# A change to a kernel

A Trainium2 kernel in raw Bass. Each change is traced through the code before it is run; then its result is given, and at the end why.

## The inputs

The reference program's inputs, by name, type and shape:

~~~text
x: float32 [8, 128, 256]
ctx_2048: float32 [8, 128, 256]
L0_attn_Wq: float32 [2048, 256]
L0_attn_Wk: float32 [512, 256]
L0_attn_Wv: float32 [512, 256]
L0_attn_Wo: float32 [256, 2048]
L0_xattn_ssm_kernel: float32 [16, 256]
L0_xattn_D: float32 [16]
L0_ffn_W_gate: float32 [16, 256]
L0_ffn_W_qkv: float32 [768, 256]
~~~

## The kernel

This version passes the check below. Parts that the changes do not touch are left out, as marked.

~~~python
import concourse.bass as bass
from concourse import mybir
from contextlib import ExitStack
FP32 = mybir.dt.float32
BF16 = mybir.dt.bfloat16
FP32R = mybir.dt.float32r
ALU = mybir.AluOpType
ACT = mybir.ActivationFunctionType
AX = mybir.AxisListType
P = 128
NB = 8
D = 256
C = D // P
NG = 4
HG = 4
NH = NG * HG
NS = 2
BH = NB // NS
TOK = BH * P
UNITS = NG * NS
XH = 16
HD = 8
NPAIR = HD * (HD + 1) // 2
PAIR_AT = [sum(HD - e for e in range(d)) for d in range(HD)]
FH = 16
FD = 16
FB = P // FD
FC = 4
CW = FC * FD
YW = 32
GROUP = 32
EPS = 1e-5
CONV = 4
COLS = ["K", "Q0", "Q1", "Q2", "Q3", "V"]
FRONT = ["K", "Q0", "Q1", "Q2", "Q3", "V", "C0"]
BODY = ["K", "Q0", "Q1", "Q2", "Q3", "C1", "C2", "C3", "C0", "V"]
LAST = ["C1", "C2", "C3"]
ROPED = ["K", "Q0", "Q1", "Q2", "Q3"]
def decoder_kernel(nc, xt_d, x_d, wqkv_d, wo_d, toep_d, dcoef_d, ctx_d, wf_d, cos_d, sin_d, ident_d,
                   anti_d, causal_d, ties_d, out_d):
    ctx = ExitStack()
    with ctx:
        def sb(name, shape, dt=FP32):
            return ctx.enter_context(nc.sbuf_tensor(name, shape, dt))
        def sem(name):
            return ctx.enter_context(nc.semaphore(name))
# ... lines 47 to 73 left out
        rot = sb("rot", [P, 2, TOK])
# ... lines 75 to 80 left out
        prob = sb("prob", [P, 2, HG * P])
        probT = sb("probT", [P, 2, HG * P])
        head_hi = sb("head_hi", [P, 2, HG * P], FP32R)
        head_lo = sb("head_lo", [P, 2, HG * P], FP32R)
# ... lines 85 to 117 left out
        bank = [ctx.enter_context(nc.psum_tensor(f"bank{i}", [P, 512], FP32)) for i in range(8)]
        proj_bank = [bank[0], bank[1]]
        score_bank = [bank[2], bank[3]]
        probT_bank, headT_bank = bank[4], bank[5]
        acc_bank = [bank[6], bank[7]]
        front_bank = dict(zip(FRONT, [bank[0], bank[1], bank[6], bank[7], bank[4], bank[0], bank[1]]))
# ... lines 124 to 160 left out
        norm_done = sem("norm_done")
        pt_done = sem("pt_done")
        ptcopy_done = sem("ptcopy_done")
        pv_done = sem("pv_done")
        head_hi_done = sem("head_hi_done")
        head_lo_done = sem("head_lo_done")
# ... lines 167 to 171 left out
        x1T_done = sem("x1T_done")
        qmix_done = sem("qmix_done")
        prod_done = sem("prod_done")
        near_done = sem("near_done")
        mixT_done = sem("mixT_done")
        mix_done = sem("mix_done")
# ... lines 178 to 207 left out
        def proj_count(u, i):
            return len(FRONT) + len(BODY) * u + i + 1
        def item_bank(i):
            return proj_bank[(len(FRONT) + i) % 2]
        def rope_count(u_next, name):
            return len(ROPED) * u_next + ROPED.index(name) + 1
        def rope_parity(j_next, name):
            return (len(ROPED) * j_next + ROPED.index(name)) % 2
        def two_back(eng, done, n, k):
            if k >= 2:
                eng.wait_ge(done, 4 * n + k - 1)
        def at_least(eng, done, n, back):
            if not (isinstance(n, int) and n < back):
                eng.wait_ge(done, n - back + 1)
        block = ctx.enter_context(nc.Block())
        def phase_a(eng, unit):
            for v in range(NG - 1):
                unit(v, 0, True, True)
                unit(v, 1, True, True)
            unit(NG - 1, 0, True, False)
            unit(NG - 1, 1, False, False)
        NEAR, FAR = range(0, HD // 2), range(HD // 2, HD)
        CLOSE, NEXT, LEFT, WIDE = range(0, 2), range(2, 3), range(3, 6), range(6, HD)
        def pair_products(eng, b, j, distances):
            q = qmix[:, j, :].rearrange("p (a i) -> p a i", i=HD)
            pr = prod[:, j, :, :, :].rearrange("p a j i -> p a (j i)")
            y = y36[:, b, :, :, :].rearrange("p c h n -> p (c h) n")
            for d in distances:
                at, n = PAIR_AT[d], HD - d
                last = eng.tensor_tensor(pr[:, :, d * HD:d * HD + (n - 1) * (HD + 1) + 1:HD + 1],
                                         y[:, :, at:at + n], q[:, :, 0:n], ALU.mult)
                if d:
                    last = eng.tensor_tensor(pr[:, :, d:d + (n - 1) * (HD + 1) + 1:HD + 1],
                                             y[:, :, at:at + n], q[:, :, d:HD], ALU.mult)
            return last
        @block.sync
        def _(sp):
            def load_toep(u, j):
                if not (isinstance(u, int) and u <= 1):
                    sp.wait_ge(proj_done, proj_count(u - 2, BODY.index("C3")))
                sp.dma_start(toep[:, j, :, :], toep_d[:, bass.ds(2 * u, 2), :]).then_inc(in_toep[j], 16)
# ... lines 249 to 276 left out
        def _(pe):
# ... lines 278 to 288 left out
            def v_turn(u_next, out):
                pe.wait_ge(vT_done, u_next + 1)
                for b in range(BH):
                    last = pe.transpose(out[:, b * P:(b + 1) * P], vT[:, b * P:(b + 1) * P], ident[:, :])
                last.then_inc(v_turned, 1)
            def conv(j, i, bank_out):
                hh, lb = i // 2, i % 2
                out = bank_out[:, 0:NB * NPAIR]
                for m in range(lb + 1):
                    tap = (lb - m) * P
                    last = pe.matmul(out, toep[:, j, hh, tap:tap + P],
                                     kv[:, j, m, hh * NB:(hh + 1) * NB, :],
                                     start=(m == 0), stop=(m == lb))
                last.then_inc(proj_done, 1)
            def scores(u, j, k):
                if k == 0:
                    pe.wait_ge(rope_done, len(ROPED) * (u + 1))
                if isinstance(u, int) and 4 * u + k < 2:
                    pass
                else:
                    pe.wait_ge(exp_done, 4 * u + k - 1)
                for h in range(HG):
# ... lines 311 to 330 left out
            def bank_free(u, items, i):
                if i >= 2:
                    name, un = items[i - 2], u + 1
                else:
                    name, un = BODY[len(BODY) - 2 + i], u
                if name == "V":
                    pe.wait_ge(v_done, un + 1)
                elif name == "C0":
                    pe.wait_ge(conv_done, CONV * un + 1)
                elif name[0] == "C":
                    pe.wait_ge(conv_done, CONV * u + int(name[1]) + 1)
                else:
                    pe.wait_ge(cos_done, rope_count(un, name))
            def unit(v, j, has_next, has_more):
                u = 2 * v + j
                items = BODY if has_next else LAST
                def item(name):
                    if name not in items:
                        return
                    i = items.index(name)
                    bank_free(u, items, i)
                    if name == "C0":
                        pe.wait_ge(kv_done, u + 2)
                        pe.wait_ge(toep_done, u + 2)
                        conv(1 - j, 0, item_bank(i))
                    elif name[0] == "C":
                        conv(j, int(name[1]), item_bank(i))
                    else:
                        if name == "K" and j == 0:
                            pe.wait_ge(x_lo_done, 2)
                        if name in ("K", "Q2") and j == 1:
                            pe.wait_ge(w_lo_done, 2 * v + (3 if name == "K" else 4))
                        project(1 - j, name, item_bank(i))
                def turn(k):
                    t = 4 * u + k
                    pe.wait_ge(norm_done, t + 1)
                    if k:
                        pe.wait_ge(ptcopy_done, t)
                    for h in range(HG):
                        last = pe.transpose(probT_bank[:, h * P:(h + 1) * P],
                                            prob[:, k % 2, h * P:(h + 1) * P], ident[:, :])
                    last.then_inc(pt_done, 1)
                def values(k):
                    t = 4 * u + k
                    if k == 0:
                        pe.wait_ge(v_done, u + 1)
                    pe.wait_ge(ptcopy_done, t + 1)
                    if k:
                        pe.wait_ge(head_lo_done, t)
                    pe.matmul(headT_bank[:, :], v_tok[:, j, k * P:(k + 1) * P], probT[:, k % 2, :],
                              start=True, stop=True).then_inc(pv_done, 1)
                def output(k):
                    t = 4 * u + k
                    if k == 0:
                        pe.wait_ge(wo_lo_done, v + 1)
                    pe.wait_ge(head_lo_done, t + 1)
                    for h in range(HG):
                        for n, (hp, wp) in enumerate(((head_hi, wo_hi), (head_hi, wo_lo),
                                                      (head_lo, wo_hi))):
                            last = pe.matmul(acc_bank[k // 2][:, (k % 2) * D:(k % 2 + 1) * D],
                                             hp[:, k % 2, h * P:(h + 1) * P], wp[:, 4 * v + h, :],
                                             start=(h + n == 0), stop=(h == HG - 1 and n == 2))
                    last.then_inc(wo_done, 1)
                if not has_next:
                    item("C1")
                    turn(0)
                    item("C2")
                    item("C3")
                    scores(u, j, 2)
                    values(0)
                    turn(1)
                    pe.wait_ge(conv_done, CONV * UNITS)
                    x1_turn(0, 0)
                    scores(u, j, 3)
                    x1_turn(1, 1)
                    output(0)
                    values(1)
                    turn(2)
                    output(1)
                    values(2)
                    turn(3)
                    mix_turn(0, 0)
                    pe.wait_ge(in_ffn, 48)
                    values(3)
                    x2_turn(0, 0)
                    gate_project(0, 0)
                    pe.wait_ge(acc_done, 2 * UNITS - 1)
                    kv_project(0, 0, 0)
                    kv_project(0, 0, 1)
                    output(2)
                    query_project(0, 0)
                    x1_turn(2, 0)
                    output(3)
                    return
                item("K")
                turn(0)
                item("Q0")
                values(0)
                item("Q1")
                scores(u, j, 2)
                output(0)
                item("Q2")
                turn(1)
                item("Q3")
                values(1)
                item("C1")
                scores(u, j, 3)
                output(1)
                item("C2")
                turn(2)
                item("C3")
                values(2)
                scores(u + 1, 1 - j, 0)
                item("C0")
                turn(3)
                output(2)
                values(3)
                item("V")
                scores(u + 1, 1 - j, 1)
                v_turn(u + 1, item_bank(BODY.index("V")))
                output(3)
            def x1_turn(b, j):
                pe.wait_ge(ln1[4], b + 1)
                if b in (1, 3):
                    pe.wait_ge(qmix_done, b)
                elif b:
                    pe.wait_ge(x2copy_done, max(1, b - 2))
                for c in range(C):
                    last = pe.transpose(mix_bank[:, c * P:(c + 1) * P], x[:, b, c * P:(c + 1) * P],
                                        ident[:, :])
                last.then_inc(x1T_done, 1)
            def mix_turn(b, j):
                pe.wait_ge(mixT_done, b + 1)
                pe.wait_ge(qmix_done, min(b + 3, NB) if b else 2)
                for c in range(C):
                    last = pe.transpose(mix_bank[:, c * P:(c + 1) * P], mixT[:, j, c * P:(c + 1) * P],
                                        ident[:, :])
                last.then_inc(mix_done, 1)
            def x2_turn(b, j):
                pe.wait_ge(ln2[5], b + 1)
                for c in range(C):
                    last = pe.transpose(mix_bank[:, c * P:(c + 1) * P], x[:, b, c * P:(c + 1) * P],
                                        ident[:, :])
                last.then_inc(x2T_done, 1)
            def gate_project(b, j):
                pe.wait_ge(x2copy_done, b + 1)
                at_least(pe, kblock_done, b, 1)
                for c in range(C):
                    last = pe.matmul(tf_bank[:, D:D + FH], x2T[:, j, c * P:(c + 1) * P],
                                     wf[:, c, 3 * D:3 * D + FH], start=(c == 0), stop=(c == C - 1))
                last.then_inc(gate_mm_done, 1)
            def kv_project(b, j, c):
                if c == 0:
                    at_least(pe, masked_done, b, 1)
                    at_least(pe, ynorm_done, b, 3)
                last = pe.matmul(kvf_bank[:, :], x2T[:, j, c * P:(c + 1) * P], wf[:, c, D:3 * D],
                                 start=(c == 0), stop=(c == C - 1))
                if c == C - 1:
                    last.then_inc(kvf_done, 1)
            def query_project(b, j):
                pe.wait_ge(gate_done, b + 1)
                for n in range(C):
                    for c in range(C):
                        last = pe.matmul(tf_bank[:, n * P:(n + 1) * P], wf[:, c, n * P:(n + 1) * P],
                                         x2T[:, j, c * P:(c + 1) * P], start=(c == 0), stop=(c == C - 1))
                last.then_inc(qT_done, 1)
            def key_turn(b):
                pe.wait_ge(krep_done, b + 1)
                pe.wait_ge(qf_done, b + 1)
                for e in range(2):
                    last = pe.transpose(tf_bank[:, e * P:(e + 1) * P], krep[:, e * P:(e + 1) * P], ident[:, :])
                last.then_inc(ksT_done, 1)
            def fscores(b, j, pair):
                if pair == 0:
                    pe.wait_ge(kblock_done, b + 1)
                if 4 * b + 2 * pair > 1:
                    pe.wait_ge(fexp_done, 4 * b + 2 * pair - 1)
                both = (2 * pair, 2 * pair + 1)
                bank_of = [fscore_bank[(4 * b + c) % 3] for c in range(FC)]
                for c in both:
                    pe.matmul(bank_of[c][:, :].rearrange("p (h k) -> p h k", k=P), identb[:, :],
                              causal[:, :].unsqueeze(1).to_broadcast([P, 4, P]), start=True, stop=False)
                for n in range(C):
                    for c in both:
                        rows = slice(c * GROUP, (c + 1) * GROUP)
                        last = pe.matmul(bank_of[c][:, n * D:(n + 1) * D], qf[rows, j, n, :],
                                         kblock[rows, j, :], start=False, stop=(n == C - 1),
                                         tile_position=(c * GROUP, 0))
                        if n == C - 1:
                            last.then_inc(fscores_done, 1)
            def fturn(b, c):
                pe.wait_ge(fexp_done, 4 * b + c + 1)
                at_least(pe, fptcopy_done, 4 * b + c, 1)
                for h in range(4):
                    last = pe.transpose(fprobT_bank[:, h * P:(h + 1) * P],
                                        prob[:, c % 2, h * P:(h + 1) * P], ident[:, :])
                last.then_inc(fpt_done, 1)
            def fvalues(b, c):
                pe.wait_ge(fptcopy_done, 4 * b + c + 1)
                if c == 0:
                    pe.wait_ge(vext_done, b + 1)
                    at_least(pe, yT_copied, b, 1)
                for h in range(4):
                    last = pe.matmul(y_bank[h * YW:(h + 1) * YW, c * P:(c + 1) * P], vext[:, b, :],
                                     probT[:, c % 2, h * P:(h + 1) * P], start=True, stop=True,
                                     tile_position=(0, h * YW))
                if c == FC - 1:
                    last.then_inc(yT_done, 1)
            def y_turn(b):
                pe.wait_ge(yT_copied, b + 1)
                pe.wait_ge(masked_done, min(b + 3, NB))
                at_least(pe, ynorm_done, b, 1)
                for c in range(FC):
                    last = pe.transpose(kvf_bank[:, c * P:(c + 1) * P], yT[:, c * P:(c + 1) * P],
                                        ident[:, :])
                last.then_inc(y_done, 1)
            phase_a(pe, unit)
            key_turn(0)
            x1_turn(3, 1)
            pe.wait_ge(mask_done, 1)
            fscores(0, 0, 0)
            mix_turn(1, 1)
            fscores(0, 0, 1)
            x2_turn(1, 1)
            gate_project(1, 1)
            pe.wait_ge(acc_done, 2 * UNITS)
            kv_project(1, 1, 0)
            def seq(i):
                if 0 <= i < NB:
                    fturn(i, 0)
                if 1 <= i + 1 < NB:
                    kv_project(i + 1, (i + 1) % 2, 1)
                    query_project(i + 1, (i + 1) % 2)
                if 0 <= i - 1 < NB:
                    fvalues(i - 1, 3)
                if i == 0:
                    x1_turn(4, 0)
                if 2 <= i + 2 < NB:
                    mix_turn(i + 2, i % 2)
                if 0 <= i < NB:
                    fturn(i, 1)
                if 1 <= i + 1 < NB:
                    key_turn(i + 1)
                if 0 <= i < NB:
                    fvalues(i, 0)
                if 0 <= i - 1 < NB:
                    y_turn(i - 1)
                if 1 <= i + 1 < NB:
                    fscores(i + 1, (i + 1) % 2, 0)
                if 2 <= i + 2 < NB:
                    x2_turn(i + 2, i % 2)
                if 0 <= i < NB:
                    fturn(i, 2)
                    fvalues(i, 1)
                if 2 <= i + 2 < NB:
                    gate_project(i + 2, i % 2)
                if 5 <= i + 5 < NB:
                    x1_turn(i + 5, (i + 1) % 2)
                if 2 <= i + 2 < NB:
                    kv_project(i + 2, i % 2, 0)
                if 0 <= i < NB:
                    fturn(i, 3)
                    fvalues(i, 2)
                if 1 <= i + 1 < NB:
                    fscores(i + 1, (i + 1) % 2, 1)
            for i in range(NB + 1):
                seq(i)
        @block.scalar
        def _(act):
            act.dma_start(w_raw[:, :, 0:3 * P], wqkv_d[:, 0, :, 0:3 * P]).then_inc(in_w_first, 16)
            act.dma_start(w_raw[:, :, 3 * P:], wqkv_d[:, 0, :, 3 * P:]).then_inc(in_w, 16)
            def split_w(g, part, uses):
                if g == 0 and part == 0:
                    act.wait_ge(in_w_first, 16)
                elif g == 0 or part == 0:
                    act.wait_ge(in_w, 16 * g + 16)
                if uses is not None:
                    act.wait_ge(proj_done, uses)
                cols = slice(part * 3 * P, (part + 1) * 3 * P)
                act.copy(w_hi[:, :, cols], w_raw[:, :, cols]).then_inc(w_hi_done, 1)
            def split_wo(g):
                act.wait_ge(in_wo, 16 * g + 16)
                act.copy(wo_hi[:, bass.ds(HG * g, HG), :], wo_raw[:, :, :]).then_inc(wo_hi_done, 1)
            act.wait_ge(in_xt, 16)
            act.copy(x_hi[:, 0, :, :], x_raw[:, :, :]).then_inc(x_hi_done, 1)
            split_w(0, 0, None)
            split_w(0, 1, None)
            def rotate(u_next, j_next, name, bank_in, count):
                r, par = rope_count(u_next, name), rope_parity(j_next, name)
                act.wait_ge(proj_done, count)
                if not (isinstance(r, int) and r <= 2):
                    act.wait_ge(sin_done, r - 2)
                H2 = P // 2
                act.copy(rot[0:H2, par, :], bank_in[H2:P, :])
                act.copy(rot[H2:P, par, :], bank_in[0:H2, :]).then_inc(rot_done, 1)
            def copy_vT(bank_in, count):
                act.wait_ge(proj_done, count)
                act.copy(vT[:, :], bank_in[:, :]).then_inc(vT_done, 1)
            def copy_v(u_next, j_next, bank_in):
                act.wait_ge(v_turned, u_next + 1)
                act.copy(v_tok[:, j_next, :], bank_in[:, :]).then_inc(v_done, 1)
            def conv_copy(j, i, h, bank_in, count):
                act.wait_ge(proj_done, count)
                act.copy(y36[:, :, i % 2, h, :],
                         bank_in[:, 0:NB * NPAIR].rearrange("p (b n) -> p b n", b=NB)
                         ).then_inc(conv_done, 1)
            def exps(u, k):
                t = 4 * u + k
                act.wait_ge(max_done, t + 1)
                if not (isinstance(t, int) and t < 2):
                    act.wait_ge(pt_done, t - 1)
                for h in range(HG):
                    last = act.activation(prob[:, k % 2, h * P:(h + 1) * P],
                                          score_bank[k % 2][:, h * P:(h + 1) * P], ACT.Exp,
                                          bias=neg_max[:, k % 2, h:h + 1],
                                          accum_out=den[:, k % 2, h:h + 1])
                last.then_inc(exp_done, 1)
            for n, name in enumerate(ROPED):
                rotate(0, 0, name, front_bank[name], n + 1)
            act.wait_ge(in_xt, 32)
            act.copy(x_hi[:, 1, :, :], x_raw[:, :, :]).then_inc(x_hi_done, 1)
            copy_vT(front_bank["V"], FRONT.index("V") + 1)
            copy_v(0, 0, front_bank["V"])
            exps(0, 0)
            conv_copy(0, 0, 0, front_bank["C0"], FRONT.index("C0") + 1)
            split_wo(0)
            exps(0, 1)
            def unit(v, j, has_next, has_more):
                u = 2 * v + j
                items = BODY if has_next else LAST
                def item(name):
                    if name not in items:
                        return
                    at = items.index(name)
                    if name == "V":
                        copy_vT(item_bank(at), proj_count(u, at))
                    elif name == "C0":
                        conv_copy(1 - j, 0, 4 * v + 2 * j + 2, item_bank(at), proj_count(u, at))
                    elif name[0] == "C":
                        i = int(name[1])
                        conv_copy(j, i, 4 * v + 2 * j + i // 2, item_bank(at), proj_count(u, at))
                    else:
                        rotate(u + 1, j + 1, name, item_bank(at), proj_count(u, at))
                def head_copy(k):
                    t = 4 * u + k
                    act.wait_ge(pv_done, t + 1)
                    two_back(act, wo_done, u, k)
                    act.copy(head_hi[:, k % 2, :], headT_bank[:, :]).then_inc(head_hi_done, 1)
                if not has_next:
                    item("C1")
                    item("C2")
                    item("C3")
                    head_copy(0)
                    mix_query(0, 0)
                    exps(u, 2)
                    exps(u, 3)
                    head_copy(1)
                    mix_query(1, 1)
                    head_copy(2)
                    x2_copy(0, 0)
                    head_copy(3)
                    return
                item("K")
                item("Q0")
                head_copy(0)
                item("Q1")
                exps(u, 2)
                item("Q2")
                item("Q3")
                head_copy(1)
                item("C1")
                exps(u, 3)
                item("C2")
                if j == 0 and has_more:
                    split_w(v + 1, 0, proj_count(u, BODY.index("Q1")))
                item("C3")
                head_copy(2)
                exps(u + 1, 0)
                item("C0")
                if j == 1:
                    split_wo(v + 1)
                head_copy(3)
                item("V")
                if j == 0 and has_more:
                    split_w(v + 1, 1, proj_count(u, BODY.index("V")))
                copy_v(u + 1, 1 - j, item_bank(BODY.index("V")))
                exps(u + 1, 1)
            def mix_query(b, j):
                act.wait_ge(x1T_done, b + 1)
                at_least(act, prod_done, b, 2)
                act.copy(qmix[:, j, :], mix_bank[:, 0:D]).then_inc(qmix_done, 1)
            def x2_copy(b, j):
                act.wait_ge(x2T_done, b + 1)
                act.copy(x2T[:, j, :], mix_bank[:, 0:D]).then_inc(x2copy_done, 1)
            def gate_copy(b):
                act.wait_ge(gate_mm_done, b + 1)
                at_least(act, chosen_done, b, 1)
                act.mul(gate[:, :], tf_bank[:, D:D + FH], -1.0).then_inc(gate_done, 1)
            def query_copy(b, j):
                act.wait_ge(qT_done, b + 1)
                act.mul(w_raw[:, j, 0:D], tf_bank[:, 0:D], FD ** -0.5).then_inc(qf_done, 1)
            def gate_exp(b):
                act.wait_ge(gneg_done, b + 1)
                at_least(act, gprob_done, b, 1)
                act.activation(gexp[:, :], gate[:, :], ACT.Exp, bias=gneg[:, 0:1], scale=-1.0,
                               accum_out=gsum[:, 0:1]).then_inc(gexp_done, 1)
            def key_copy(b, j):
                act.wait_ge(ksT_done, b + 1)
                act.copy(kblock[:, j, :], tf_bank[:, 0:D]).then_inc(kblock_done, 1)
            def values_in(b):
                act.wait_ge(shared_done, b + 1)
                act.wait_ge(gprob_done, b + 1)
                act.wait_ge(const_set, 1)
                act.activation(vext[:, b, 0:FD], kv_shared[:, 1, :], ACT.Copy,
                               scale=gprob[:, 0:1]).then_inc(vext_done, 1)
            def fexps(b, c):
                act.wait_ge(fmax_done, 4 * b + c + 1)
                at_least(act, fpt_done, 4 * b + c, 2)
                scored = fscore_bank[(4 * b + c) % 3]
                for h in range(4):
                    last = act.activation(prob[:, c % 2, h * P:(h + 1) * P], scored[:, h * P:(h + 1) * P],
                                          ACT.Exp, bias=fneg_max[:, c, h:h + 1])
                last.then_inc(fexp_done, 1)
            def fprob_copy(b, c):
                act.wait_ge(fpt_done, 4 * b + c + 1)
                act.copy(probT[:, c % 2, :], fprobT_bank[:, :]).then_inc(fptcopy_done, 1)
            def yT_copy(b):
                act.wait_ge(yT_done, b + 1)
                at_least(act, y_done, b, 1)
                act.copy(yT, y_bank[:, :]).then_inc(yT_copied, 1)
            phase_a(act, unit)
            gate_copy(0)
            gate_exp(0)
            query_copy(0, 0)
            mix_query(2, 0)
            values_in(0)
            key_copy(0, 0)
            mix_query(3, 1)
            fexps(0, 0)
            def seq(i):
                if 1 <= i + 1 < NB:
                    x2_copy(i + 1, (i + 1) % 2)
                if 0 <= i - 1 < NB:
                    fprob_copy(i - 1, 2)
                if 1 <= i < NB:
                    fexps(i, 0)
                if 5 <= i + 4 < NB:
                    mix_query(i + 4, i % 2)
                if 1 <= i + 1 < NB:
                    gate_copy(i + 1)
                if 0 <= i - 1 < NB:
                    fprob_copy(i - 1, 3)
                if 0 <= i < NB:
                    fexps(i, 1)
                if 1 <= i + 1 < NB:
                    gate_exp(i + 1)
                if 0 <= i < NB:
                    fprob_copy(i, 0)
                if i == 0:
                    mix_query(4, 0)
                if 0 <= i < NB:
                    fexps(i, 2)
                if 1 <= i + 1 < NB:
                    query_copy(i + 1, (i + 1) % 2)
                if 0 <= i - 1 < NB:
                    yT_copy(i - 1)
                if 1 <= i + 1 < NB:
                    values_in(i + 1)
                    key_copy(i + 1, (i + 1) % 2)
                if 0 <= i < NB:
                    fprob_copy(i, 1)
                    fexps(i, 3)
            for i in range(NB + 1):
                seq(i)
        @block.vector
        def _(dve):
            def take_cos(u_next, j_next, name, bank_in):
                r, par = rope_count(u_next, name), rope_parity(j_next, name)
                dve.wait_ge(rot_done, r)
                if not (isinstance(r, int) and r <= 2):
                    dve.wait_ge(rope_done, r - 2)
                dve.tensor_tensor(t_cos[:, par, :].rearrange("p (b t) -> p b t", b=BH),
                                  bank_in[:, :].rearrange("p (b t) -> p b t", b=BH),
                                  cos[:, :].unsqueeze(1).to_broadcast([P, BH, P]),
                                  ALU.mult).then_inc(cos_done, 1)
            def add_sin(u_next, j_next, name):
                r, par = rope_count(u_next, name), rope_parity(j_next, name)
                if name == "K":
                    dst = k_rope[:, j_next % 2, :]
                else:
                    dst = q_rope[:, j_next % 2, int(name[1]), :]
                dve.wait_ge(cos_done, r)
                dve.wait_ge(sin_done, r)
                dve.tensor_tensor(dst, t_cos[:, par, :], t_sin[:, par, :], ALU.add
                                  ).then_inc(rope_done, 1)
# ... lines 826 to 829 left out
            def split_lo(lo, raw, hi, hi_ready, count, done):
                dve.wait_ge(hi_ready, count)
                dve.tensor_tensor(lo, raw, hi.bitcast(FP32), ALU.subtract).then_inc(done, 1)
            def split_w(g, part):
                cols = slice(part * 3 * P, (part + 1) * 3 * P)
                split_lo(w_lo[:, :, cols], w_raw[:, :, cols], w_hi[:, :, cols], w_hi_done,
                         2 * g + part + 1, w_lo_done)
            def add_skip(u, j):
                dve.wait_ge(in_toep[j], 8 * (u - j) + 16)
                for hh in range(2):
                    last = dve.scalar_tensor_tensor(toep[:, j, hh, 0:P], anti[:, :],
                                                    dcoef[:, bass.ds(2 * u + hh, 1)],
                                                    toep[:, j, hh, 0:P], ALU.mult, ALU.add)
                last.then_inc(toep_done, 1)
# ... lines 844 to 854 left out
            def row_max(u, k):
                t = 4 * u + k
                dve.wait_ge(scores_done, t + 1)
                dve.tensor_reduce(neg_max[:, k % 2, :],
                                  score_bank[k % 2][:, :].rearrange("p (h k) -> p h k", h=HG),
                                  axis=AX.X, op=ALU.max, negate=True).then_inc(max_done, 1)
            def invert(u, k):
                t = 4 * u + k
                dve.wait_ge(exp_done, t + 1)
                dve.reciprocal(rden[:, k % 2, :], den[:, k % 2, :]).then_inc(rden_done, 1)
# ... lines 865 to 868 left out
            invert(0, 1)
            def accumulate(u, j, a):
                dve.wait_ge(wo_done, 4 * u + 2 * a + 2)
                if a == 0:
                    dve.wait_ge(in_x, 16)
                own = x[:, j * BH + 2 * a:j * BH + 2 * a + 2, :]
                dve.tensor_tensor(own, acc_bank[a][:, :].rearrange("p (b n) -> p b n", b=2), own,
                                  ALU.add).then_inc(acc_done, 1)
            def unit(v, j, has_next, has_more):
                u = 2 * v + j
                def cos_item(name):
                    take_cos(u + 1, j + 1, name, item_bank(BODY.index(name)))
                def add_item(name):
                    add_sin(u + 1, j + 1, name)
                def prob_copy(k):
                    t = 4 * u + k
                    dve.wait_ge(pt_done, t + 1)
                    two_back(dve, pv_done, u, k)
                    dve.tensor_copy(probT[:, k % 2, :], probT_bank[:, :]).then_inc(ptcopy_done, 1)
                def head_low(k):
                    t = 4 * u + k
                    dve.wait_ge(head_hi_done, t + 1)
                    dve.tensor_tensor(head_lo[:, k % 2, :], headT_bank[:, :],
                                      head_hi[:, k % 2, :].bitcast(FP32), ALU.subtract
                                      ).then_inc(head_lo_done, 1)
                if not has_next:
                    first_stats(0)
                    prob_copy(0)
                    row_max(u, 2)
                    first_apply(0, 0)
                    first_apply(1, 1)
                    prob_copy(1)
                    head_low(0)
                    row_max(u, 3)
                    invert(u, 2)
                    dve.wait_ge(conv_done, CONV * UNITS)
                    dve.wait_ge(qmix_done, 1)
                    pair_products(dve, 0, 0, CLOSE)
                    invert(u, 3)
                    head_low(1)
                    prob_copy(2)
                    pair_products(dve, 0, 0, NEXT).then_inc(near_done, 1)
                    dve.wait_ge(near_done, 1)
                    mix_sum(0, 0)
                    prob_copy(3)
                    add_mix(0, 0)
                    norm_stats(0, ln2, 0, x[:, 0, :])
                    norm_aggr(0, ln2, 0)
                    norm_eps(0, ln2, 0)
                    head_low(2)
                    second_apply(0, 0)
                    accumulate(u, j, 0)
                    dve.wait_ge(in_ffn, 48)
                    dve.tensor_copy(causal[:, :], causal_raw[:, :])
                    dve.tensor_copy(identb[:, :], ident[:, :]).then_inc(mask_done, 1)
                    first_apply(2, 0)
                    head_low(3)
                    gating(0)
                    return
                prob_copy(0)
                cos_item("K")
                add_item("K")
                head_low(0)
                cos_item("Q0")
                add_item("Q0")
                row_max(u, 2)
                cos_item("Q1")
                add_item("Q1")
                invert(u, 2)
                prob_copy(1)
                add_skip(u + 1, 1 - j)
                cos_item("Q2")
                add_item("Q2")
                head_low(1)
                cos_item("Q3")
                add_item("Q3")
                row_max(u, 3)
                accumulate(u, j, 0)
                prob_copy(2)
                invert(u, 3)
                if j == 0 and has_more:
                    split_w(v + 1, 0)
                head_low(2)
                row_max(u + 1, 0)
                prob_copy(3)
                invert(u + 1, 0)
                head_low(3)
                if j == 0 and has_more:
                    split_w(v + 1, 1)
                row_max(u + 1, 1)
                accumulate(u, j, 1)
                invert(u + 1, 1)
            def first_stats(s):
                dve.wait_ge(acc_done, 2 * (UNITS - 1 + s))
                for i in range(BH):
                    last = dve.bn_stats(stats[:, i, :], x[:, s * BH + i, :])
                last.then_inc(ln1[0], 1)
                dve.wait_ge(ln1[0], s + 1)
                for i in range(BH):
                    last = dve.bn_aggr(mean_var1[:, s * BH + i, :], stats[:, i, :])
                last.then_inc(ln1[1], 1)
                dve.wait_ge(ln1[1], s + 1)
                dve.tensor_scalar(var_eps1[:, s * BH:(s + 1) * BH], mean_var1[:, s * BH:(s + 1) * BH, 1],
                                  EPS, None, ALU.add).then_inc(ln1[2], 1)
            def first_apply(b, j):
                dve.wait_ge(ln1[3], b // BH + 1 if isinstance(b, int) else NS)
                dve.tensor_scalar(x[:, b, :], x[:, b, :], mean_var1[:, b, 0:1], rstd1[:, bass.ds(b, 1)],
                                  ALU.subtract, ALU.mult).then_inc(ln1[4], 1)
            def norm_stats(n, ln, b, src):
                dve.wait_ge(ln[0], b + 1)
                dve.bn_stats(stats_of[n][:, :], src).then_inc(ln[1], 1)
            def norm_aggr(n, ln, b):
                dve.wait_ge(ln[1], b + 1)
                dve.memset(carrier[:, n:n + 1], 0.0)
                dve.bn_aggr(mean_var_of[n][:, :], stats_of[n][:, :]).then_inc(ln[2], 1)
            def norm_eps(n, ln, b):
                dve.wait_ge(ln[2], b + 1)
                dve.tensor_scalar(var_eps_of[n][:, :], mean_var_of[n][:, 1:2], EPS, None, ALU.add
                                  ).then_inc(ln[3], 1)
            def norm_apply(n, ln, b, src, out):
                dve.wait_ge(ln[4], b + 1)
                dve.tensor_scalar(out, src, mean_var_of[n][:, 0:1], rstd_of[n][:, 0:1],
                                  ALU.subtract, ALU.mult).then_inc(ln[5], 1)
            def second_apply(b, j):
                norm_apply(0, ln2, b, x[:, b, :], x[:, b, :])
            def mix_sum(b, j):
                dve.wait_ge(prod_done, b + 1)
                at_least(dve, mix_done, b, 2)
                dve.tensor_reduce(mixT[:, j, :], prod[:, j, :, :, :], axis=AX.X, op=ALU.add
                                  ).then_inc(mixT_done, 1)
            def add_mix(b, j):
                dve.wait_ge(mix_done, b + 1)
                dve.wait_ge(ln1[4], b + 1)
                dve.tensor_tensor(x[:, b, :], mix_bank[:, 0:D], x[:, b, :], ALU.add).then_inc(ln2[0], 1)
            def mix_norm(b, j):
                add_mix(b, j)
                norm_stats(0, ln2, b, x[:, b, :])
                norm_aggr(0, ln2, b)
                norm_eps(0, ln2, b)
                second_apply(b, j)
            def gating(b):
                dve.wait_ge(gate_done, b + 1)
                at_least(dve, gexp_done, b, 1)
                dve.tensor_reduce(gneg[:, 0:1], gate[:, :], axis=AX.X, op=ALU.min).then_inc(gneg_done, 1)
                dve.wait_ge(gneg_done, b + 1)
                dve.scalar_tensor_tensor(gscore[:, :], gate[:, :], gneg[:, 0:1], ties[:, :],
                                         ALU.is_equal, ALU.mult).then_inc(gscore_done, 1)
                dve.wait_ge(gscore_done, b + 1)
                dve.tensor_reduce(gbest[:, 0:1], gscore[:, :], axis=AX.X, op=ALU.max
                                  ).then_inc(gbest_done, 1)
                dve.wait_ge(gbest_done, b + 1)
                dve.tensor_scalar(chosen[:, :], gscore[:, :], gbest[:, 0:1], None, ALU.is_equal
                                  ).then_inc(chosen_done, 1)
            kz = krep[:, :].rearrange("p (n x) -> p n x", x=P + FD)[:, :, 0:P].rearrange(
                "p n (g x) -> p n g x", x=2 * FD)[:, :, :, 0:FD]
            def share(b):
                dve.wait_ge(chosen_done, b + 1)
                dve.wait_ge(kvf_done, b + 1)
                dve.tensor_tensor(kv_masked[:, :, :, :],
                                  kvf_bank[:, :].rearrange("p (n d h) -> p n d h", n=2, h=FH),
                                  chosen[:, :].unsqueeze(1).unsqueeze(2).to_broadcast([P, 2, FD, FH]),
                                  ALU.mult).then_inc(masked_done, 1)
                dve.wait_ge(gexp_done, b + 1)
                at_least(dve, vext_done, b, 1)
                dve.reciprocal(gprob[:, 0:1], gsum[:, 0:1]).then_inc(gprob_done, 1)
                dve.wait_ge(masked_done, b + 1)
                dve.tensor_reduce(kv_shared[:, :, :], kv_masked[:, :, :, :], axis=AX.X, op=ALU.add).then_inc(shared_done, 1)
                dve.wait_ge(shared_done, b + 1)
                at_least(dve, ksT_done, b, 1)
                dve.tensor_copy(kz, kv_shared[:, 0, :].unsqueeze(1).unsqueeze(1).to_broadcast([P, 2, FC, FD])
                                ).then_inc(krep_done, 1)
            def frow_max(b, c):
                dve.wait_ge(fscores_done, 4 * b + c + 1)
                dve.tensor_reduce(fneg_max[:, c, :],
                                  fscore_bank[(4 * b + c) % 3][:, :].rearrange("p (h k) -> p h k", h=4),
                                  axis=AX.X, op=ALU.max, negate=True).then_inc(fmax_done, 1)
            y = kvf_bank[:, :].rearrange("p (h d) -> p h d", h=FH)
            def y_flat(b):
                return ynorm[b % 2][:, :, :].rearrange("p h d -> p (h d)")
            def y_invert(b):
                dve.wait_ge(y_done, b + 1)
                dve.reciprocal(yden[:, :], y[:, :, FD]).then_inc(yden_done, 1)
            def y_scale(b):
                dve.wait_ge(yden_done, b + 1)
                dve.tensor_tensor(ynorm[b % 2][:, :, :], y[:, :, 0:FD],
                                  yden[:, :].unsqueeze(2).to_broadcast([P, FH, FD]), ALU.mult
                                  ).then_inc(ynorm_done, 1)
            phase_a(dve, unit)
            share(0)
            first_apply(3, 1)
            mix_sum(1, 1)
            accumulate(UNITS - 1, 1, 1)
            frow_max(0, 0)
            add_mix(1, 1)
            norm_stats(0, ln2, 1, x[:, 1, :])
            norm_aggr(0, ln2, 1)
            norm_eps(0, ln2, 1)
            frow_max(0, 1)
            def seq(i):
                if 0 <= i - 2 < NB:
                    y_invert(i - 2)
                    y_scale(i - 2)
                if 1 <= i + 1 < NB:
                    second_apply(i + 1, (i + 1) % 2)
                if i == 0:
                    first_stats(1)
                if 0 <= i - 3 < NB:
                    norm_apply(1, ln3, i - 3, y_flat(i - 3), x[:, i - 3, :])
                if 1 <= i < NB:
                    frow_max(i, 0)
                    frow_max(i, 1)
                if i == 0:
                    gating(1)
                if 2 <= i + 2 < NB:
                    mix_sum(i + 2, i % 2)
                if i == 0:
                    first_apply(4, 0)
                elif 1 <= i + 1 < NB:
                    gating(i + 1)
                if 0 <= i < NB:
                    frow_max(i, 2)
                if 0 <= i - 2 < NB:
                    norm_stats(1, ln3, i - 2, y_flat(i - 2))
                    norm_aggr(1, ln3, i - 2)
                    norm_eps(1, ln3, i - 2)
                if 1 <= i + 1 < NB:
                    share(i + 1)
                if 2 <= i + 2 < NB:
                    add_mix(i + 2, i % 2)
                    norm_stats(0, ln2, i + 2, x[:, i + 2, :])
                    norm_aggr(0, ln2, i + 2)
                    norm_eps(0, ln2, i + 2)
                if 0 <= i < NB:
                    frow_max(i, 3)
                if 5 <= i + 5 < NB:
                    first_apply(i + 5, (i + 1) % 2)
            for i in range(NB + 3):
                seq(i)
        @block.gpsimd
        def _(pool):
            def pairs(u_next, head, buf, distances=range(HD)):
                if not (isinstance(u_next, int) and u_next <= 1):
                    pool.wait_ge(proj_done, proj_count(u_next - 2, BODY.index("C3")))
# ... lines 1112 to 1118 left out
            def times_sin(u_next, j_next, name):
                r, par = rope_count(u_next, name), rope_parity(j_next, name)
                pool.wait_ge(rot_done, r)
                if not (isinstance(r, int) and r <= 2):
                    pool.wait_ge(rope_done, r - 2)
                pool.tensor_tensor(t_sin[:, par, :].rearrange("p (b t) -> p b t", b=BH),
                                   rot[:, par, :].rearrange("p (b t) -> p b t", b=BH),
                                   sin[:, :].unsqueeze(1).to_broadcast([P, BH, P]), ALU.mult
                                   ).then_inc(sin_done, 1)
# ... lines 1128 to 1132 left out
            def split_wo(g):
                pool.wait_ge(wo_hi_done, g + 1)
                heads = bass.ds(HG * g, HG)
                pool.tensor_tensor(wo_lo[:, heads, :], wo_raw[:, :, :], wo_hi[:, heads, :].bitcast(FP32),
                                   ALU.subtract).then_inc(wo_lo_done, 1)
            def normalize(u, k):
                pool.wait_ge(rden_done, 4 * u + k + 1)
                own = prob[:, k % 2, :].rearrange("p (h k) -> p h k", h=HG)
                pool.tensor_tensor(own, own, rden[:, k % 2, :].unsqueeze(2).to_broadcast([P, HG, P]),
                                   ALU.mult).then_inc(norm_done, 1)
# ... lines 1143 to 1145 left out
            def unit(v, j, has_next, has_more):
                u = 2 * v + j
                def sin_item(name):
                    times_sin(u + 1, j + 1, name)
                if not has_next:
                    pool.wait_ge(const_set, 1)
                    power(rstd1[:, 0:BH], var_eps1[:, 0:BH], ln1, 1)
                    pool.wait_ge(conv_done, CONV * UNITS)
                    pool.wait_ge(qmix_done, 1)
                    pair_products(pool, 0, 0, WIDE)
                    normalize(u, 2)
# ... lines 1157 to 1171 left out
            def second_power(b):
                power(rstd_of[0][:, :], var_eps_of[0][:, :], ln2, b + 1)
            def products(b, j, distances):
                if distances[0] == 0:
                    pool.wait_ge(qmix_done, b + 1)
                    at_least(pool, mixT_done, b, 2)
                last = pair_products(pool, b, j, distances)
                if distances[-1] == HD - 1:
                    last.then_inc(prod_done, 1)
            def add_ffn(b):
                pool.wait_ge(ynorm_done, b + 1)
                pool.wait_ge(ln2[5], b + 1)
                y_flat = ynorm[b % 2][:, :, :].rearrange("p h d -> p (h d)")
                pool.tensor_tensor(y_flat, y_flat, x[:, b, :], ALU.add).then_inc(ln3[0], 1)
            def power(dst, src, ln, count):
                pool.wait_ge(ln[-3], count)
                pool.tensor_tensor(dst, src, half_pow[:, 0:dst.shape[1]], ALU.pow).then_inc(ln[-2], 1)
# ... lines 1189 to 1201 left out
            def seq(i):
                if 0 <= i < NB:
                    add_ffn(i)
                if 5 <= i + 5 < NB:
                    products(i + 5, (i + 1) % 2, NEAR)
                    products(i + 5, (i + 1) % 2, FAR)
                if 0 <= i < NB:
                    power(rstd_of[1][:, :], var_eps_of[1][:, :], ln3, i + 1)
                if 4 <= i + 4 < NB:
                    second_power(i + 4)
            for i in range(NB + 1):
                seq(i)
def _layouts(a):
# ... lines 1215 to 1217 left out
    L = {}
# ... lines 1219 to 1248 left out
def kernel(**inputs):
# ... lines 1250 to 1253 left out
    for name, a in _layouts(inputs).items():
        arrays[f"in_{name}"] = a
        args.append(nc.dram_tensor(f"in_{name}", a.shape, mybir.dt.from_np(a.dtype),
                                   kind="ExternalInput").ap())
    out = nc.dram_tensor("out", (NB, P, D), FP32, kind="ExternalOutput").ap()
# ... lines 1259 to 1262 left out
~~~

## The check

Each version is built for the chip and then run in the instruction-level simulator with its race detector on. The run must end, and the outputs must be finite and agree with the reference within bounds. A version can fail by a data race, a semaphore race, a deadlock, NaN or inf, wrong values, a read of memory that it has not written, or a refusal by the build. The simulator fills memory that was never written with NaN and refuses most reads of bytes that still belong to an earlier tile.

## Change 1, to the kernel above

~~~diff
--- before.py
+++ after.py
@@ -409,17 +409,19 @@
                     output(1)
                     values(2)
                     turn(3)
+                    x1_turn(2, 0)
                     mix_turn(0, 0)
+                    values(3)
+                    output(2)
+                    x2_turn(0, 0)
                     pe.wait_ge(in_ffn, 48)
-                    values(3)
-                    x2_turn(0, 0)
                     gate_project(0, 0)
+                    x1_turn(3, 1)
                     pe.wait_ge(acc_done, 2 * UNITS - 1)
                     kv_project(0, 0, 0)
                     kv_project(0, 0, 1)
-                    output(2)
                     query_project(0, 0)
-                    x1_turn(2, 0)
+                    mix_turn(1, 1)
                     output(3)
                     return
                 item("K")
@@ -451,7 +453,7 @@
                 output(3)
             def x1_turn(b, j):
                 pe.wait_ge(ln1[4], b + 1)
-                if b in (1, 3):
+                if b in (1, 2):
                     pe.wait_ge(qmix_done, b)
                 elif b:
                     pe.wait_ge(x2copy_done, max(1, b - 2))
@@ -461,7 +463,7 @@
                 last.then_inc(x1T_done, 1)
             def mix_turn(b, j):
                 pe.wait_ge(mixT_done, b + 1)
-                pe.wait_ge(qmix_done, min(b + 3, NB) if b else 2)
+                pe.wait_ge(qmix_done, min(b + 3, NB))
                 for c in range(C):
                     last = pe.transpose(mix_bank[:, c * P:(c + 1) * P], mixT[:, j, c * P:(c + 1) * P],
                                         ident[:, :])
@@ -546,15 +548,13 @@
                 last.then_inc(y_done, 1)
             phase_a(pe, unit)
             key_turn(0)
-            x1_turn(3, 1)
             pe.wait_ge(mask_done, 1)
             fscores(0, 0, 0)
-            mix_turn(1, 1)
-            fscores(0, 0, 1)
             x2_turn(1, 1)
             gate_project(1, 1)
+            kv_project(1, 1, 0)
+            fscores(0, 0, 1)
             pe.wait_ge(acc_done, 2 * UNITS)
-            kv_project(1, 1, 0)
             def seq(i):
                 if 0 <= i < NB:
                     fturn(i, 0)
@@ -634,6 +634,11 @@
                 act.copy(y36[:, :, i % 2, h, :],
                          bank_in[:, 0:NB * NPAIR].rearrange("p (b n) -> p b n", b=NB)
                          ).then_inc(conv_done, 1)
+            def last_prob_copy():
+                t = 4 * UNITS - 1
+                act.wait_ge(pt_done, t + 1)
+                act.wait_ge(pv_done, t - 1)
+                act.copy(probT[:, 1, :], probT_bank[:, :]).then_inc(ptcopy_done, 1)
             def exps(u, k):
                 t = 4 * u + k
                 act.wait_ge(max_done, t + 1)
@@ -687,7 +692,8 @@
                     head_copy(1)
                     mix_query(1, 1)
                     head_copy(2)
-                    x2_copy(0, 0)
+                    last_prob_copy()
+                    mix_query(2, 0)
                     head_copy(3)
                     return
                 item("K")
@@ -759,16 +765,17 @@
                 at_least(act, y_done, b, 1)
                 act.copy(yT, y_bank[:, :]).then_inc(yT_copied, 1)
             phase_a(act, unit)
+            x2_copy(0, 0)
             gate_copy(0)
             gate_exp(0)
+            mix_query(3, 1)
             query_copy(0, 0)
-            mix_query(2, 0)
             values_in(0)
             key_copy(0, 0)
-            mix_query(3, 1)
+            x2_copy(1, 1)
             fexps(0, 0)
             def seq(i):
-                if 1 <= i + 1 < NB:
+                if 2 <= i + 1 < NB:
                     x2_copy(i + 1, (i + 1) % 2)
                 if 0 <= i - 1 < NB:
                     fprob_copy(i - 1, 2)
@@ -905,24 +912,24 @@
                     dve.wait_ge(qmix_done, 1)
                     pair_products(dve, 0, 0, CLOSE)
                     invert(u, 3)
+                    first_apply(2, 0)
                     head_low(1)
                     prob_copy(2)
                     pair_products(dve, 0, 0, NEXT).then_inc(near_done, 1)
                     dve.wait_ge(near_done, 1)
                     mix_sum(0, 0)
-                    prob_copy(3)
+                    head_low(2)
                     add_mix(0, 0)
                     norm_stats(0, ln2, 0, x[:, 0, :])
                     norm_aggr(0, ln2, 0)
                     norm_eps(0, ln2, 0)
-                    head_low(2)
                     second_apply(0, 0)
+                    first_apply(3, 1)
+                    head_low(3)
                     accumulate(u, j, 0)
                     dve.wait_ge(in_ffn, 48)
                     dve.tensor_copy(causal[:, :], causal_raw[:, :])
                     dve.tensor_copy(identb[:, :], ident[:, :]).then_inc(mask_done, 1)
-                    first_apply(2, 0)
-                    head_low(3)
                     gating(0)
                     return
                 prob_copy(0)
@@ -1054,24 +1061,24 @@
                                   yden[:, :].unsqueeze(2).to_broadcast([P, FH, FD]), ALU.mult
                                   ).then_inc(ynorm_done, 1)
             phase_a(dve, unit)
+            mix_sum(1, 1)
             share(0)
-            first_apply(3, 1)
-            mix_sum(1, 1)
-            accumulate(UNITS - 1, 1, 1)
-            frow_max(0, 0)
             add_mix(1, 1)
             norm_stats(0, ln2, 1, x[:, 1, :])
             norm_aggr(0, ln2, 1)
             norm_eps(0, ln2, 1)
+            accumulate(UNITS - 1, 1, 1)
+            second_apply(1, 1)
+            frow_max(0, 0)
             frow_max(0, 1)
             def seq(i):
                 if 0 <= i - 2 < NB:
                     y_invert(i - 2)
                     y_scale(i - 2)
-                if 1 <= i + 1 < NB:
-                    second_apply(i + 1, (i + 1) % 2)
                 if i == 0:
                     first_stats(1)
+                elif 2 <= i + 1 < NB:
+                    second_apply(i + 1, (i + 1) % 2)
                 if 0 <= i - 3 < NB:
                     norm_apply(1, ln3, i - 3, y_flat(i - 3), x[:, i - 3, :])
                 if 1 <= i < NB:
~~~

### Trace

1. Hunks in order.
 - PE, last unit (v=3, j=1, u=7): `x1_turn(2, 0)` moves ahead of `mix_turn(0, 0)`. `values(3)` and `output(2)` move up, and `x1_turn(3, 1)` and `mix_turn(1, 1)` enter. Touches mix_bank, headT_bank, acc_bank[1].
 - `x1_turn`: b=2 now waits on qmix_done, b=3 on x2copy_done. `mix_turn`: b=0 now waits for qmix_done 3.
 - PE after phase_a: two turns gone; `kv_project(1, 1, 0)` moves above `fscores(0, 0, 1)` and the wait for acc_done 16.
 - ACT: `last_prob_copy` added (probT slot 1, probT_bank, ptcopy_done). `mix_query(2, 0)` moves into the last unit (qmix slot 0), `x2_copy(0, 0)` moves out of it.
 - ACT after it: `mix_query(3, 1)` earlier, `x2_copy(1, 1)` ahead of `fexps(0, 0)`.
 - DVE: `first_apply(2, 0)`, `head_low(2)`, `first_apply(3, 1)` and `head_low(3)` move; `prob_copy(3)` removed.
 - DVE after it: `mix_sum(1, 1)`, `accumulate(..., 1)` and `second_apply(1, 1)` reordered.

2. mix_bank reuse. Writes now run x1(0), x1(1), x1(2), mix(0), x2(0), x1(3), mix(1), x2(1), x1(4), mix(2), x2(2), x1(5).
 - x1(1) waits qmix 1, x1(2) qmix 2, mix(0) qmix 3.
 - x2(0) waits ln2[5] 1, which follows `add_mix(0)`. x1(3) waits x2copy 1, mix(1) qmix 4, x2(1) ln2[5] 2.
 - x1(4) waits x2copy max(1, 2) = 2, mix(2) qmix 5, x1(5) x2copy 3.
 Each write waits for the previous reader; the changed conditions match the new order.

3. Is `last_prob_copy` ordered? t=31: it waits pt_done 32 and pv_done 30. `values(1)` was the last reader of probT slot 1, and it gives pv_done 30. The ptcopy_done increment comes from ACT instead of DVE. `turn(3)` waits `ptcopy_done, t` = 31 before giving pt_done 32, so the 32nd increment follows the 31st, and `values(3)` waits 32. ACT may read PSUM and write SBUF. No semaphore race here.

4. `output(2)` used to follow `pe.wait_ge(acc_done, 2 * UNITS - 1)`. It overwrites acc_bank[1], last read by unit 6's `accumulate(.., 1)`, acc_done 14. Is 14 still ordered? `first_stats(0)` waits `acc_done, 2 * (UNITS - 1)` = 14, and `x1_turn(0, 0)` waits ln1[4], which comes later on that chain. PE has passed it, so that removed cover is replaced. `kv_project(0)` still follows acc_done 15, and `kv_project(1, 1, 0)` waits masked_done 1. The bank names of kvf_bank and y_bank are left out; the old first kv_project also ran with only 15, so bank kvf_bank does not need 16.

5. Deadlock walk.
 - PE `turn(3)`: norm_done 32, ptcopy 31. x1(2): ln1[4] 3, from `first_apply(2, 0)`, before `head_low(1)` on DVE.
 - ACT: `head_copy(2)`, `last_prob_copy`, `mix_query(2, 0)` (x1T 3, prod_done 1). Then mix(0): mixT 1, qmix 3.
 - `values(3)`: head_lo 31, from `head_low(2)`, which follows `mix_sum(0, 0)` and not `add_mix`. No cycle.
 - `head_copy(3)`: pv 32, wo_done 30 (`output(1)`). DVE `second_apply(0)`, `first_apply(3)`, `head_low(3)`, acc 15 follow.
 - x1(3) then `mix_query(3, 1)` with prod_done 2; `query_copy(0, 0)` frees key_turn. mix(1) needs `mix_sum(1, 1)`, the first DVE call after gating.
 - `second_apply(1, 1)` gives x2(1), then `x2_copy(1, 1)`, `fexps(0, 0)` and fexp_done 1 for `fscores(0, 0, 1)`.
 The Pool order is partly left out; the printed chain has no cycle.

6. qmix slot 0: who still reads it when `mix_query(2, 0)` overwrites it? `qmix[:, j, :]` with j=0 is read for b=0 by Pool (WIDE and, in lines left out, presumably LEFT) and also by DVE: `pair_products(dve, 0, 0, CLOSE)` and `pair_products(dve, 0, 0, NEXT).then_inc(near_done, 1)`. The writer has `act.wait_ge(x1T_done, 3)` and `at_least(act, prod_done, 2, 2)`, that is prod_done 1. It does not wait on near_done.

7. Is NEXT ordered through another chain?
 - DVE order is: invert(3), first_apply(2), head_low(1), prob_copy(2), NEXT, near_done wait, mix_sum(0).
 - x1T_done 3 needs ln1[4] 3 (before NEXT), qmix 2, and earlier PE work: `turn(3)` with ptcopy 31 (prob_copy(2), before NEXT) and norm_done 32 from rden_done 32 (`invert(u, 3)`, before NEXT).
 - `head_copy(2)`: pv_done 31 needs ptcopy 31 and head_lo 30, both before NEXT. Its wo_done wait is 29.
 - `last_prob_copy`: pt_done 32 and pv_done 30, the same.
 Every DVE increment on the path precedes NEXT in the DVE queue.

8. Does prod_done 1 carry near_done? The Pool lines that give it are left out. DVE itself runs `dve.wait_ge(near_done, 1)` right before `mix_sum`, which then waits prod_done 1. That self-wait would be idle if Pool waited on near_done first, so the printed code points to prod_done covering Pool's share only. Nor can Pool have learned of NEXT through mixT_done or ln2, since those come after prod_done 1.

9. Did the old order cover it? `mix_query(2, 0)` stood after `query_copy(0, 0)`: qT_done 1 comes after `x2_turn(0, 0)`, which waits ln2[5] 1, past NEXT and mix_sum on DVE. The move drops that cover. The Trainium skill says the engines run in parallel and that unsynced access to the same memory is a hazard; here ACT writes 256 columns of qmix slot 0 while DVE's two NEXT instructions may still read them.

10. Slot 1: `mix_query(3, 1)` waits prod_done 2, and only Pool is seen to read slot 1 for b=1. prod slot 0: DVE finishes before mix_sum through near_done. mixT slot 1 is first written by `mix_sum(1, 1)`. head_hi/head_lo reuse keeps its wo_done waits. These close.

11. Weighing. Banks, ptcopy_done and progress hold. The one open access is the ACT write of `qmix[:, 0, :]` against DVE's NEXT read, ordered by nothing printed; the residual doubt is the unseen Pool increment of prod_done. The forecast is a data race on qmix.

Verdict before the run: it fails with a data race (chance of passing: 30 in 100).

### Result

The version failed with a data race.

~~~text
RaceCondition: Single-core race (core 0)
WRITE(rot) without proper synchronization with prior op READ(rot) which is DVE instruction #265, but this WRITE is only synchronized with DVE instructions through #264.
Prior Instruction I-3827 : DVE TensorTensor out=[dt.float32@q_rope_set+16:[[4096, 128], [64, 32], [9, 6]]] in=[dt.float32@y36_set+15:[[9216, 128], [36, 32], [1, 6]], dt.float32@rot_set:[[1024, 128], [8, 32], [1, 6]]] op=AluOpType.mult 
Current Instruction I-2792 : ACT TensorCopy wait:S[prod_done]>=1 out=[dt.float32@rot_set:[[1024, 128], [1, 256]]] in=[dt.float32@bank0_set:[[512, 128], [1, 256]]]  update:S[qmix_done]++1
~~~

## Trying a fix

Steps 6 to 9 found it. ACT I-2792, waiting `prod_done` 1, is `mix_query(2, 0)`; DVE #265 (I-3827), six-wide at d = 2, is NEXT's first product. `rot` is likely the storage under `qmix`. The repair must supply `near_done` 1 to ACT.

~~~diff
--- before.py
+++ after.py
@@ -694,4 +694,5 @@
                     head_copy(2)
                     last_prob_copy()
+                    act.wait_ge(near_done, 1)
                     mix_query(2, 0)
                     head_copy(3)
~~~

`near_done` reaches 1 when the second NEXT product completes, after every DVE read of `qmix` slot 0 for b = 0, so the overwrite becomes ordered. NEXT needs only `prob_copy(2)` and earlier work, none of it behind `mix_query(2, 0)`, so no cycle appears. `mix_query(3, 1)` shows no DVE reader of slot 1. The remaining risk is a second fault hidden in the reordered tail, where the Pool order and some bank names are left out. Chance of passing: 84 in 100.

The patched version passed the check.

The run confirms that the wait on `near_done` 1 closes the reported race and that no further fault shows in the simulator; the patched version was not run on a chip. The patch cures the fault and keeps the whole change. It gives up only the overlap of `mix_query(2, 0)` with the `NEXT` products, which was the fault. `head_copy(3)`, queued behind it on ACT, already came after them: its `pv_done` 32 comes from `values(3)`, which stands on PE after `mix_turn(0, 0)` and its wait for `mixT_done` 1. The try's "must" is too strong: by the printed code a wait on ACT for `mixT_done` 1, which `mix_sum(0, 0)` gives after `NEXT`, would order the overwrite as well; that was not run.

## Why change 1 failed

The rule is that unsynchronised accesses by parallel engines to the same memory are a hazard; it comes from the Trainium skill's big-picture page, and the missing edge is in the code and the message. Before the change the call stood after `x2_copy(0, 0)` as well as `query_copy(0, 0)`, so ACT was already past `x2T_done` 1. A chip has no such edge either and could multiply by block 2's values; not run.

The trace in hindsight. The forecast was right, and for the right cause. Step 7 decided it, after step 6 named the overwrite and the missing wait. Recounted, its pv_done 31, head_lo 30, wo_done 29, pt_done 32 and pv_done 30 hold. Step 8 rested on left-out Pool lines and inferred that prod_done 1 does not carry near_done; the message settles this, since ACT's prod_done wait leaves the write without order after the `NEXT` read. The patched version, with one added wait, also settles in the simulator the bank, ptcopy_done and progress doubts of steps 2 to 5, the kvf_bank reliance included.

To carry over. When a buffer's overwrite is moved earlier on one engine, list every engine that reads the old contents and find, for each, a wait or a chain of waits that orders the overwrite after its reads; here prod_done covered Pool's share of the products, while DVE's `NEXT` share was signalled first by near_done, and otherwise only by later DVE increments such as the ln2[5] that the old order relied on.
